# A change to a kernel

A Trainium2 kernel in Tile for eight cores. Each change is traced through the code before it is run; then its result is given, and at the end why.

## The inputs

From the reference program:

~~~python
kernel_name = 'mk_flamingo_gated_d2_seqx_r4_c39691'
~~~

The reference program's inputs, by name, type and shape, before any split over the cores:

~~~text
x: bfloat16 [2, 512, 1024]
ctx_4096: bfloat16 [2, 1024, 1024]
g_xattn: bfloat16 [2]
g_ffn: bfloat16 [2]
L0_xattn_x1_scale: bfloat16 [1]
L0_xattn_x1_zp: bfloat16 [1]
L0_xattn_x2_scale: bfloat16 [1]
L0_xattn_x2_zp: bfloat16 [1]
L0_ffn_W_org: bfloat16 [1024, 1024]
L0_ffn_lora_down: bfloat16 [8, 1024, 64]
L0_ffn_lora_up: bfloat16 [8, 64, 1024]
L0_ffn_lora_keys: bfloat16 [8, 128]
L0_ffn_Wq: bfloat16 [128, 1024]
L1_xattn_Wq: bfloat16 [1024, 1024]
L1_xattn_Wk: bfloat16 [1024, 256]
L1_xattn_Wv: bfloat16 [1024, 256]
L1_xattn_Wo: bfloat16 [1024, 1024]
L1_ffn_gate_w: bfloat16 [1025, 3]
L1_ffn_gate_b: bfloat16 [3]
L1_ffn_w1: bfloat16 [3, 1024, 1024]
L1_ffn_b1: bfloat16 [3, 1024]
L1_ffn_w2: bfloat16 [3, 1024, 1024]
L1_ffn_b2: bfloat16 [3, 1024]
~~~

## The kernel

This version passes the check below.

~~~python
import math
import numpy as np
import concourse.bass as bass
import concourse.tile as tile
from concourse import mybir
from concourse.libnrt import PhysicalAddress
from concourse.kernels.custom_comms import subchip_allgather
from concourse.kernels.custom_comms.operand import DstId, remote_transfer
F32 = mybir.dt.float32
BF = mybir.dt.bfloat16
U8 = mybir.dt.uint8
AF = mybir.ActivationFunctionType
ALU = mybir.AluOpType
AX = mybir.AxisListType
PSUM = bass.MemoryType.PSUM
GROUPS = [list(range(8))]
N_ARMS = subchip_allgather.NODE * (1 if subchip_allgather.plan(4, 0) == subchip_allgather.plan(4, 1) else 4)
D = 1024
KT = 8
HD = 32
def input_shard_spec():
    return {
        "x": ("core_a", ("core_b", "hbm"), None),
        "ctx_4096": ("core_a", None, None),
        "L0_ffn_W_org": (("core_a", "core_b", "hbm"), None),
    }
def kernel(tc, ins, outs):
    nc = tc.nc
    out = outs[0]
    S, V, A, P, T = nc.sync, nc.vector, nc.scalar, nc.gpsimd, nc.tensor
    ident_np = np.eye(128, dtype=np.float32)
    vt = np.zeros((8, 128, 2), np.float32)
    bm = np.zeros((8, 128, 16), np.float32)
    for r in range(8):
        row = (r % 4) * 128 + np.arange(128)
        vl = int(512 * 0.3)
        vt[r, :, 0] = (row < vl) / (vl * 1024.0)
        vt[r, :, 1] = (row >= vl) / ((512 - vl) * 1024.0)
        for R in range(8):
            bm[r, :, R] = float(R // 4 == r // 4)
            bm[r, :, 8 + R] = float(R == 4 * (r // 4))
    ident_d = nc.inline_tensor(ident_np, name="ident_np")
    vt_d = nc.inline_tensor(vt.reshape(8 * 128, 2), name="vt_np")
    bm_d = nc.inline_tensor(bm.reshape(8 * 128, 16), name="bm_np")
    import contextlib
    with contextlib.ExitStack() as es:
        wp = es.enter_context(tc.tile_pool(name="wp", bufs=7))
        cp = es.enter_context(tc.tile_pool(name="cp", bufs=1))
        xp = es.enter_context(tc.tile_pool(name="xp", bufs=2))
        sp = es.enter_context(tc.tile_pool(name="sp", bufs=4))
        p2 = es.enter_context(tc.tile_pool(name="p2", bufs=3, space=PSUM))
        p1 = es.enter_context(tc.tile_pool(name="p1", bufs=2, space=PSUM))
        pid = nc.sync.partition_id()
        pidg = nc.gpsimd.partition_id()
        x_bf = cp.tile([128, D], BF, name="x_bf")
        S.dma_start(out=x_bf[:], in_=ins["x"][0])
        craw = wp.tile([128, KT, D], BF, name="craw", tag="w")
        cv = ins["ctx_4096"][0].rearrange("(k p) n -> p k n", p=128)
        sc_bf = cp.tile([128, 8], BF, name="sc_bf")
        for i, (nm, w) in enumerate(
            (("g_xattn", 2), ("g_ffn", 2), ("L0_xattn_x1_scale", 1), ("L0_xattn_x1_zp", 1),
             ("L0_xattn_x2_scale", 1), ("L0_xattn_x2_zp", 1))
        ):
            c0 = i * 2 if i < 2 else i + 2
            A.dma_start(out=sc_bf[:, c0:c0 + w], in_=ins[nm][None, :].to_broadcast([128, w]))
        for k in range(0, KT, 2):
            S.dma_start(out=craw[:, k:k + 2, :], in_=cv[:, k:k + 2, :])
        early = wp.tile([128, 8 * D], BF, name="early", tag="w")
        early2 = wp.tile([128, 8 * D], BF, name="early2", tag="w")
        wo_raw = early2[:, 4096:5120]
        S.dma_start(out=wo_raw[:], in_=ins["L0_ffn_W_org"][:, :])
        ident = cp.tile([128, 128], BF, name="ident")
        P.dma_start(out=ident[:], in_=ident_d[:, :])
        vtm = cp.tile([128, 2], F32, name="vtm")
        P.dma_start(out=vtm[:], in_=vt_d[bass.ds(pidg * 128, 128), :])
        bmm = cp.tile([128, 16], F32, name="bmm")
        P.dma_start(out=bmm[:], in_=bm_d[bass.ds(pidg * 128, 128), :])
        cown = early[:, 0:2048].rearrange("p (a n) -> p a n", a=2)
        S.dma_start(
            out=cown[:],
            in_=ins["ctx_4096"][0, bass.ds((pid % 4) * 256, 256), :].rearrange("(k p) n -> p k n", p=128),
        )
        wkv = early[:, 2048:6144].rearrange("p (a k n) -> p a k n", a=2, k=KT)
        S.dma_start(out=wkv[:, 0], in_=ins["L1_xattn_Wk"].rearrange("(k p) n -> p k n", p=128))
        S.dma_start(out=wkv[:, 1], in_=ins["L1_xattn_Wv"].rearrange("(k p) n -> p k n", p=128))
        lwq = early2[:, 6144:7168]
        S.dma_start(out=lwq[:], in_=ins["L0_ffn_Wq"][:, :])
        lkeys = cp.tile([8, 128], BF, name="lkeys")
        A.dma_start(out=lkeys[:], in_=ins["L0_ffn_lora_keys"][:, :])
        lora = wp.tile([128, 2, KT, 512], BF, name="lora", tag="w")
        ldv = ins["L0_ffn_lora_down"].rearrange("e (k p) r -> p k e r", p=128)
        for k in range(KT):
            S.dma_start(
                out=lora[:, 0, k, :].rearrange("p (e r) -> p e r", e=8), in_=ldv[:, k]
            )
        lup = lora[:, 1].rearrange("p k n -> p (k n)").rearrange("p (j n) -> p j n", j=4)
        S.dma_start(
            out=lup, in_=ins["L0_ffn_lora_up"].rearrange("e r n -> (e r) n").rearrange("(j p) n -> p j n", p=128)
        )
        gw_bf = cp.tile([128, KT, 3], BF, name="gw_bf")
        A.dma_start(out=gw_bf[:], in_=ins["L1_ffn_gate_w"][0:D, :].rearrange("(k p) n -> p k n", p=128))
        gwl = cp.tile([128, 6], BF, name="gwl")
        A.dma_start(out=gwl[:, 0:3], in_=ins["L1_ffn_gate_w"][D:D + 1, :].to_broadcast([128, 3]))
        A.dma_start(out=gwl[:, 3:6], in_=ins["L1_ffn_gate_b"][None, :].to_broadcast([128, 3]))
        b1T = cp.tile([128, 3, KT], BF, name="b1T")
        for e in range(3):
            A.dma_start(out=b1T[:, e, :], in_=ins["L1_ffn_b1"][e].rearrange("(k p) -> p k", p=128))
        b2 = cp.tile([1, 3, D], BF, name="b2")
        A.dma_start(out=b2[:], in_=ins["L1_ffn_b2"][None, :, :])
        def load_w(name, ap):
            t = wp.tile([128, KT, D], BF, name=name, tag="w")
            S.dma_start(out=t[:], in_=ap)
            return t
        sc = cp.tile([128, 8], F32, name="sc")
        V.tensor_copy(sc[:], sc_bf[:])
        rs = cp.tile([128, 2], F32, name="rs")
        V.reciprocal(rs[:, 0:1], sc[:, 4:5])
        V.reciprocal(rs[:, 1:2], sc[:, 6:7])
        tg = cp.tile([128, 4], F32, name="tg")
        A.activation(tg[:], sc[:, 0:4], AF.Tanh)
        c1 = cp.tile([128, 1], F32, name="c1")
        V.tensor_scalar(c1[:], tg[:, 0:1], sc[:, 4:5], sc[:, 6:7], ALU.mult, ALU.mult)
        nhalf = cp.tile([128, 1], F32, name="nhalf")
        V.memset(nhalf[:], -0.5)
        ones_bf = cp.tile([128, 128], BF, name="ones_bf")
        V.memset(ones_bf[:], 1.0)
        ones_f = cp.tile([1, 128], F32, name="ones_f")
        V.memset(ones_f[:], 1.0)
        K2 = [cp.tile([128, D], BF, name=f"K2_{u}") for u in range(4)]
        V2 = cp.tile([128, KT, 8, HD + 1], BF, name="V2")
        m4z = [cp.tile([128, 4, 128], BF, name=f"m4z{u}") for u in range(4)]
        for u in range(4):
            P.memset(K2[u][32:64, :], 1.0)
            P.memset(K2[u][96:128, :], 1.0)
            P.memset(m4z[u][:], 0.0)
        P.memset(V2[:], 1.0)
        def stats(xt):
            st = sp.tile([128, 2, 6], F32, name="st")
            for i in range(2):
                V.bn_stats(st[:, i, :], xt[:, i * 512:(i + 1) * 512])
            mv = sp.tile([128, 2], F32, name="mv")
            V.bn_aggr(mv[:], st[:])
            ve = sp.tile([128, 1], F32, name="ve")
            V.tensor_scalar(ve[:], mv[:, 1:2], 1e-5, None, ALU.add)
            rstd = sp.tile([128, 1], F32, name="rstd")
            P.tensor_tensor(rstd[:], ve[:], nhalf[:], ALU.pow)
            nmr = sp.tile([128, 1], F32, name="nmr")
            V.tensor_scalar(nmr[:], mv[:, 0:1], rstd[:], -1.0, ALU.mult, ALU.mult)
            return mv, rstd, nmr
        def transpose_to(dst, src_bf, sub=None):
            pt = p1.tile([128, KT, 128], BF, name="pt", tag="b1")
            for k in range(KT):
                T.transpose(pt[:, k, :], src_bf[:, k * 128:(k + 1) * 128], ident[:])
            if sub is None:
                V.tensor_copy(dst[:, 0:4, :], pt[:, 0:4, :])
                A.copy(dst[:, 4:8, :], pt[:, 4:8, :])
            else:
                V.tensor_scalar(dst[:], pt[:], sub, None, ALU.subtract)
        def norm_T(xt, name):
            mv, rstd, nmr = stats(xt)
            h = xp.tile([128, D], BF, name="h")
            V.tensor_scalar(h[:], xt[:], rstd[:], nmr[:], ALU.mult, ALU.add)
            hT = xp.tile([128, KT, 128], BF, name="hT")
            transpose_to(hT, h)
            return hT, rstd, nmr
        _, rstd, nmr = stats(x_bf)
        qa = sp.tile([128, 2], F32, name="qa")
        V.tensor_scalar(qa[:, 0:1], rstd[:], rs[:, 0:1], None, ALU.mult)
        V.tensor_scalar(qa[:, 1:2], nmr[:], rs[:, 0:1], sc[:, 5:6], ALU.mult, ALU.add)
        q1u = cp.tile([128, D], U8, name="q1u")
        V.tensor_scalar(q1u[:], x_bf[:], qa[:, 0:1], qa[:, 1:2], ALU.mult, ALU.add)
        q1b = cp.tile([128, D], BF, name="q1b")
        V.tensor_scalar(q1b[:], q1u[:], sc[:, 5:6], None, ALU.subtract)
        q1T = xp.tile([128, KT, 128], BF, name="hT")
        transpose_to(q1T, q1b)
        q2 = wp.tile([128, KT, D], BF, name="q2", tag="w")
        q2u = early2[:, 0:4096].bitcast(U8).rearrange("p (k n) -> p k n", k=KT)
        for k in range(KT):
            eng = (A, P)[k % 2]
            if eng is A:
                A.activation(q2u[:, k, :], craw[:, k, :], AF.Identity, scale=rs[:, 1:2], bias=sc[:, 7:8])
            else:
                P.tensor_scalar(q2u[:, k, :], craw[:, k, :], rs[:, 1:2], sc[:, 7:8], ALU.mult, ALU.add)
            V.tensor_scalar(q2[:, k, :], q2u[:, k, :], sc[:, 7:8], None, ALU.subtract)
        def gemm(ps, hT, w, first=True, last=True, wsel=None):
            for n in range(2):
                for k in range(KT):
                    T.matmul(ps[:, n * 512:(n + 1) * 512], lhsT=hT[:, k, :], rhs=w(k, n),
                             start=first and k == 0, stop=last and k == KT - 1)
        ps_a = p2.tile([128, D], F32, name="ps_a", tag="b2")
        gemm(ps_a, q1T, lambda k, n: q2[:, k, n * 512:(n + 1) * 512])
        x1 = xp.tile([128, D], F32, name="xres")
        for n in range(2):
            s = slice(n * 512, (n + 1) * 512)
            V.scalar_tensor_tensor(x1[:, s], ps_a[:, s], c1[:], x_bf[:, s], ALU.mult, ALU.add)
        wT = early2[:, 5120:6144].rearrange("p (k n) -> p k n", k=KT)
        transpose_to(wT, wo_raw)
        wTall = wp.tile([128, 8, KT * 128], BF, name="wTall", tag="w")
        with tc.collective(replica_groups=GROUPS, shared_outs=[wTall[:]], sems=1, stream="w") as cc:
            inc = cc.remote_dma_broadcast_einops(
                wTall[:], early2[:, 5120:6144], remote_sem=cc.sems[0], repeat="R p f -> S p R f")
            cc.wait_inc(cc.sems[0], inc, acquire=[wTall[:]])
        wTv = wTall[:].rearrange("p r (k o) -> p r k o", k=KT)
        cT = early[:, 6144:8192].rearrange("p (k n) -> p k n", k=KT)
        for t in range(2):
            pt = p1.tile([128, KT, 128], BF, name="pt", tag="b1")
            for k in range(KT):
                T.transpose(pt[:, k, :], cown[:, t, k * 128:(k + 1) * 128], ident[:])
            A.copy(cT[:, :, t * 128:(t + 1) * 128], pt[:])
        kvo = early2[:, 7168:8192]
        ps_kv = p2.tile([128, 1024], F32, name="ps_kv", tag="b2")
        for g in range(2):
            for k in range(KT):
                T.matmul(ps_kv[:, g * 256:(g + 1) * 256], lhsT=wkv[:, 0, k, g * 128:(g + 1) * 128],
                         rhs=cT[:, k, :], start=k == 0, stop=k == KT - 1)
        for t in range(2):
            for k in range(KT):
                T.matmul(ps_kv[:, 512 + t * 256:512 + (t + 1) * 256], lhsT=cT[:, k, t * 128:(t + 1) * 128],
                         rhs=wkv[:, 1, k, :], start=k == 0, stop=k == KT - 1)
        A.copy(kvo[:], ps_kv[:])
        kvs = cp.tile([128, 4, 1024], BF, name="kvs")
        with tc.collective(replica_groups=GROUPS, shared_outs=[kvs[:]], sems=2, stream="kv") as cc:
            passed = cc.remote_sem_update_broadcast(cc.sems[1]).ins
            for arm in tc.SwitchCoreId([mybir.EngineType.Pool], n=N_ARMS):
                me = subchip_allgather.plan(4, arm.node_id_4 & 1)[arm.pa.phys]
                cc.remote_dma_fused([
                    remote_transfer(
                        dst_ids=[DstId(rid=PhysicalAddress.from_phys(w.dst).rid, pnc=PhysicalAddress.from_phys(w.dst).pnc)],
                        dma_engine_mask=w.engines, remote_sem=cc.sems[0].sem, src=kvo[:], dst=kvs[:, me.rank, :])
                    for w in me.writes])
            cc.wait_inc(cc.sems[0], 16, acquire=[kvs[:]])
            cc.wait_inc(cc.sems[1], passed.remote_sem_inc(), acquire=[kvs[:]])
        for r4 in range(4):
            P.tensor_copy(
                V2[:, 2 * r4:2 * r4 + 2].rearrange("p t v c -> p (t v) c")[:, :, 0:HD],
                kvs[:, r4, 512:1024].rearrange("p (x d) -> p x d", d=HD))
        for g in range(2):
            for a in range(2):
                for i in range(2):
                    P.tensor_copy(
                        K2[2 * g + a][64 * i:64 * i + HD, :].rearrange("p (r c) -> p r c", r=4),
                        kvs[64 * i + 32 * a:64 * i + 32 * a + HD, :, g * 256:(g + 1) * 256])
        pk = p1.tile([128, 64], F32, name="pk", tag="b1")
        pkb = pk[:].bitcast(BF)
        T.transpose(pkb[:, 0:8], lkeys[:], ident[0:8, 0:8])
        kT = cp.tile([128, 8], BF, name="kT")
        V.tensor_copy(kT[:], pkb[:, 0:8])
        pg = p1.tile([128, KT, 8], F32, name="pg", tag="b1")
        for k in range(KT):
            T.matmul(pg[:, k, :], lhsT=lwq[:, k * 128:(k + 1) * 128], rhs=kT[:], start=True, stop=True)
        Gm = cp.tile([128, KT, 8], BF, name="Gm")
        V.tensor_scalar(Gm[:], pg[:], 1.0 / (512.0 * math.sqrt(128.0)), None, ALU.mult)
        h1T, _, _ = norm_T(x1, "h1")
        pr = p1.tile([8, 128], F32, name="pr", tag="b1")
        for k in range(KT):
            T.matmul(pr[:], lhsT=Gm[:, k, :], rhs=h1T[:, k, :], start=k == 0, stop=k == KT - 1)
        pl = cp.tile([8, 1], F32, name="pl")
        V.reduce_sum(pl[:], pr[:], axis=AX.X)
        plall = cp.tile([8, 8, 1], F32, name="plall")
        with tc.collective(replica_groups=GROUPS, shared_outs=[plall[:]], sems=1, stream="s") as cc:
            inc = cc.remote_dma_broadcast_einops(
                plall[:], pl[:], remote_sem=cc.sems[0], repeat="R p f -> S p R f")
            cc.wait_inc(cc.sems[0], inc, acquire=[plall[:]])
        ps_b = p2.tile([128, D], F32, name="ps_b", tag="b2")
        gemm(ps_b, h1T, lambda k, n: wTv[:, 4 * n:4 * n + 4, k, :], last=False)
        pd = p1.tile([128, 4, 128], F32, name="pd", tag="b1")
        for j in range(4):
            for k in range(KT):
                T.matmul(pd[:, j, :], lhsT=lora[:, 0, k, j * 128:(j + 1) * 128], rhs=h1T[:, k, :],
                         start=k == 0, stop=k == KT - 1)
        lg = sp.tile([8, 8], F32, name="lg")
        V.tensor_tensor(lg[:], plall[:, :, 0], bmm[0:8, 0:8], ALU.mult)
        ls = sp.tile([8, 1], F32, name="ls")
        V.reduce_sum(ls[:], lg[:], axis=AX.X)
        identf = cp.tile([8, 8], F32, name="identf")
        V.tensor_copy(identf[:], ident[0:8, 0:8])
        lsb = sp.tile([8, 128], F32, name="lsb")
        V.tensor_copy(lsb[:], ls[:].to_broadcast([8, 128]))
        pc = p1.tile([128, 8], F32, name="pc", tag="b1")
        T.matmul(pc[:], lhsT=lsb[:], rhs=identf[:], start=True, stop=True)
        nmx = sp.tile([128, 1], F32, name="nmx")
        V.tensor_reduce(nmx[:], pc[:], AX.X, ALU.max, negate=True)
        ce = sp.tile([128, 8], F32, name="ce")
        cs = sp.tile([128, 1], F32, name="cs")
        A.activation(ce[:], pc[:], AF.Exp, bias=nmx[:], accum_out=cs[:])
        cr = sp.tile([128, 1], F32, name="cr")
        V.reciprocal(cr[:], cs[:])
        cf = sp.tile([128, 4], F32, name="cf")
        for hh in range(2):
            q = slice(64 * hh, 64 * hh + 64)
            V.tensor_scalar(cf[q, :], ce[q, hh:8:2], cr[q, :], None, ALU.mult)
        hlT = cp.tile([128, 4, 128], BF, name="hlT")
        for j in range(4):
            V.tensor_scalar(hlT[:, j, :], pd[:, j, :], cf[:, j:j + 1], None, ALU.mult)
        for n in range(2):
            for j in range(4):
                T.matmul(ps_b[:, n * 512:(n + 1) * 512], lhsT=hlT[:, j, :], rhs=lup[:, j, n * 512:(n + 1) * 512],
                         start=False, stop=j == 3)
        x2 = xp.tile([128, D], F32, name="xres")
        for n in range(2):
            s = slice(n * 512, (n + 1) * 512)
            V.scalar_tensor_tensor(x2[:, s], ps_b[:, s], tg[:, 2:3], x1[:, s], ALU.mult, ALU.add)
        wq = load_w("wq", ins["L1_xattn_Wq"].rearrange("(k p) n -> p k n", p=128))
        wqp = wp.tile([128, KT, D], BF, name="wqp", tag="w")
        for k in range(KT):
            for g in range(2):
                P.tensor_copy(
                    wqp[:, k, g * 512:(g + 1) * 512].rearrange("p (j l d) -> p j l d", j=4, l=4),
                    wq[:, k, g * 512:(g + 1) * 512].rearrange("p (l j d) -> p j l d", j=4, l=4),
                )
        wo = load_w("wo", ins["L1_xattn_Wo"].rearrange("(k p) n -> p k n", p=128))
        w1 = [load_w(f"w1_{e}", ins["L1_ffn_w1"][e].rearrange("(k p) n -> p k n", p=128)) for e in range(3)]
        w2 = [load_w(f"w2_{e}", ins["L1_ffn_w2"][e].rearrange("(k p) n -> p k n", p=128)) for e in range(3)]
        h2T, _, _ = norm_T(x2, "h2")
        Q2 = [cp.tile([128, 4, 128], BF, name=f"Q2_{u}") for u in range(4)]
        for g in range(2):
            pq = p1.tile([128, 4, 128], F32, name="pq", tag="b1")
            for j in range(4):
                for k in range(KT):
                    T.matmul(pq[:, j, :], lhsT=wqp[:, k, g * 512 + j * 128:g * 512 + (j + 1) * 128], rhs=h2T[:, k, :], start=k == 0, stop=k == KT - 1)
            A.activation(Q2[2 * g][:], pq[:], AF.Copy, scale=HD ** -0.5)
            for i in range(2):
                V.tensor_scalar(Q2[2 * g + 1][64 * i:64 * i + 32], pq[64 * i + 32:64 * i + 64], HD ** -0.5, None, ALU.mult)
        ap_ = es.enter_context(tc.tile_pool(name="attn", bufs=3))
        OT = xp.tile([128, KT, 128], BF, name="hT")
        nms = [cp.tile([128, 4, 2], F32, name=f"nm{u}") for u in range(4)]
        def sub_max(u, j):
            for i in range(2):
                ps = p2.tile([128, D], F32, name="psM", tag="b2")
                for n in range(2):
                    T.matmul(ps[:, n * 512:(n + 1) * 512], lhsT=Q2[u][64 * i:64 * i + 32, j, :],
                             rhs=K2[u][64 * i:64 * i + 32, n * 512:(n + 1) * 512], start=True, stop=True)
                V.tensor_reduce(nms[u][:, j, i:i + 1], ps[:], AX.X, ALU.max, negate=True)
        def put_max(u):
            V.tensor_copy(m4z[u][:, :, 32:128:64], nms[u][:])
            pt = p1.tile([128, 4, 128], F32, name="ptm", tag="b1")
            for j in range(4):
                T.matmul(pt[:, j, :], lhsT=m4z[u][:, j, :], rhs=ident[:], start=True, stop=True)
            for i in range(2):
                V.tensor_copy(Q2[u][64 * i + 32:64 * i + 33], pt[64 * i + 32:64 * i + 33])
        for j in range(4):
            sub_max(0, j)
        put_max(0)
        for u in range(4):
            g, a = u // 2, u % 2
            po = p1.tile([128, 8, HD + 1], F32, name="po", tag="b1")
            pts = [None] * KT
            def pv(kt):
                for i in range(2):
                    for j in range(4):
                        T.matmul(po[:, 4 * i + j, :], lhsT=pts[kt][:, i, j * 128:(j + 1) * 128],
                                 rhs=V2[:, kt, 4 * g + a + 2 * i, :], start=kt + i + j == 0, stop=kt + i + j == KT + 3)
            for kt in range(KT):
                ps = p2.tile([128, 2, 512], F32, name="psS", tag="b2")
                for i in range(2):
                    T.matmul(ps[:, i, :], lhsT=K2[u][64 * i:64 * i + 33, kt * 128:(kt + 1) * 128],
                             rhs=Q2[u][64 * i:64 * i + 33].rearrange("p j q -> p (j q)"), start=True, stop=True)
                pts[kt] = ap_.tile([128, 2, 512], BF, name="PT")
                A.activation(pts[kt][:], ps[:], AF.Exp)
                if kt > 0:
                    pv(kt - 1)
                if u < 3 and kt % 2 == 1:
                    sub_max(u + 1, kt // 2)
            if u < 3:
                put_max(u + 1)
            pv(KT - 1)
            rc = sp.tile([128, 8], F32, name="rc")
            V.reciprocal(rc[:], po[:, :, HD])
            Ou = ap_.tile([128, 8, HD], BF, name="Ou")
            V.tensor_tensor(Ou[:], po[:, :, 0:HD], rc[:, :, None].to_broadcast([128, 8, HD]), ALU.mult)
            pto = p1.tile([128, 2, 128], BF, name="pto", tag="b1")
            for i in range(2):
                T.transpose(pto[:, i, :], Ou[:, 4 * i:4 * i + 4, :].rearrange("p j d -> p (j d)"), ident[:])
            V.tensor_copy(OT[:, 4 * g + a:4 * g + a + 3:2, :], pto[:])
        ps_o = p2.tile([128, D], F32, name="ps_o", tag="b2")
        gemm(ps_o, OT, lambda k, n: wo[:, k, n * 512:(n + 1) * 512])
        x3 = xp.tile([128, D], F32, name="xres")
        for n in range(2):
            s = slice(n * 512, (n + 1) * 512)
            V.scalar_tensor_tensor(x3[:, s], ps_o[:, s], tg[:, 1:2], x2[:, s], ALU.mult, ALU.add)
        h3T, rstd, nmr = norm_T(x3, "h3")
        junk = cp.tile([128, D], BF, name="junk")
        rsum = sp.tile([128, 1], F32, name="rsum")
        A.activation(junk[:], x3[:], AF.Abs, scale=rstd[:], bias=nmr[:], accum_out=rsum[:])
        pgl = p1.tile([128, 3], F32, name="pgl", tag="b1")
        for k in range(KT):
            T.matmul(pgl[:], lhsT=h3T[:, k, :], rhs=gw_bf[:, k, :], start=k == 0, stop=k == KT - 1)
        gwlf = cp.tile([128, 6], F32, name="gwlf")
        V.tensor_copy(gwlf[:], gwl[:])
        glg = sp.tile([128, 3], F32, name="glg")
        V.tensor_tensor(glg[:], pgl[:], gwlf[:, 3:6], ALU.add)
        pst = p1.tile([1, 2], F32, name="pst", tag="b1")
        T.matmul(pst[:], lhsT=rsum[:], rhs=vtm[:], start=True, stop=True)
        pay = cp.tile([8, 8], F32, name="pay")
        V.memset(pay[:], 0.0)
        V.tensor_copy(pay[0:1, 0:2], pst[:])
        V.tensor_copy(pay[0:1, 2:5], glg[0:1, :])
        gall = cp.tile([8, 8, 8], F32, name="gall")
        with tc.collective(replica_groups=GROUPS, shared_outs=[gall[:]], sems=1, stream="s") as cc:
            inc = cc.remote_dma_broadcast_einops(
                gall[:], pay[:], remote_sem=cc.sems[0], repeat="R p f -> S p R f")
            cc.wait_inc(cc.sems[0], inc, acquire=[gall[:]])
        acts = []
        for e, fn in ((0, AF.Tanh), (1, AF.Gelu), (2, AF.Silu)):
            pp_ = p2.tile([128, KT, 128], F32, name="pp_", tag="b2")
            b1f = sp.tile([128, KT], F32, name="b1f")
            V.tensor_copy(b1f[:], b1T[:, e, :])
            aT = cp.tile([128, KT, 128], BF, name=f"aT{e}")
            for f in range(KT):
                for k in range(KT):
                    T.matmul(pp_[:, f, :], lhsT=w1[e][:, k, f * 128:(f + 1) * 128], rhs=h3T[:, k, :],
                             start=k == 0, stop=k == KT - 1)
                A.activation(aT[:, f, :], pp_[:, f, :], fn, bias=b1f[:, f:f + 1])
            acts.append(aT)
        pgb = p1.tile([128, 64], F32, name="pgb", tag="b1")
        T.matmul(pgb[:], lhsT=ones_f[:], rhs=gall[0:1].rearrange("p r f -> p (r f)"), start=True, stop=True)
        gb = sp.tile([128, 8, 8], F32, name="gb")
        V.tensor_copy(gb[:], pgb[:].rearrange("p (r f) -> p r f", r=8))
        vts = sp.tile([128, 5], F32, name="vts")
        tmpg = sp.tile([128, 8], F32, name="tmpg")
        for f in range(5):
            m0 = 0 if f < 2 else 8
            V.tensor_tensor(tmpg[:], gb[:, :, f], bmm[:, m0:m0 + 8], ALU.mult)
            V.reduce_sum(vts[:, f:f + 1], tmpg[:], axis=AX.X)
        rat = sp.tile([128, 1], F32, name="rat")
        V.tensor_scalar(rat[:], vts[:, 0:1], 1e-8, None, ALU.add)
        V.reciprocal(rat[:], rat[:])
        V.tensor_tensor(rat[:], rat[:], vts[:, 1:2], ALU.mult)
        LG = sp.tile([128, 2, 3], F32, name="LG")
        V.scalar_tensor_tensor(LG[:, 0, :], gwlf[:, 0:3], rat[:], glg[:], ALU.mult, ALU.add)
        V.scalar_tensor_tensor(LG[:, 1, :], gwlf[:, 0:3], rat[:], vts[:, 2:5], ALU.mult, ALU.add)
        mx = sp.tile([128, 1], F32, name="mx")
        V.tensor_reduce(mx[:], LG[:, 0, :], AX.X, ALU.max)
        nmx2 = sp.tile([128, 1], F32, name="nmx2")
        V.tensor_scalar(nmx2[:], mx[:], -1.0, None, ALU.mult)
        gs = sp.tile([128, 3], F32, name="gs")
        gsum = sp.tile([128, 1], F32, name="gsum")
        A.activation(gs[:], LG[:, 0, :], AF.Exp, bias=nmx2[:], accum_out=gsum[:])
        gr = sp.tile([128, 1], F32, name="gr")
        V.reciprocal(gr[:], gsum[:])
        V.tensor_scalar(gs[:], gs[:], gr[:], None, ALU.mult)
        v1 = sp.tile([128, 1], F32, name="v1")
        V.tensor_reduce(v1[:], gs[:], AX.X, ALU.max)
        t1 = sp.tile([128, 4], F32, name="t1")
        V.tensor_tensor(t1[:, 0:1], gs[:, 0:1], gs[:, 1:2], ALU.min)
        V.tensor_tensor(t1[:, 1:2], gs[:, 0:1], gs[:, 1:2], ALU.max)
        V.tensor_tensor(t1[:, 2:3], t1[:, 1:2], gs[:, 2:3], ALU.min)
        V.tensor_tensor(t1[:, 3:4], t1[:, 0:1], t1[:, 2:3], ALU.max)
        den = sp.tile([128, 1], F32, name="den")
        V.scalar_tensor_tensor(den[:], v1[:], 1e-8, t1[:, 3:4], ALU.add, ALU.add)
        V.reciprocal(den[:], den[:])
        V.tensor_tensor(den[:], den[:], tg[:, 3:4], ALU.mult)
        wv = sp.tile([128, 2], F32, name="wv")
        V.tensor_tensor(wv[:, 0:1], v1[:], den[:], ALU.mult)
        V.tensor_tensor(wv[:, 1:2], t1[:, 3:4], den[:], ALU.mult)
        gt = sp.tile([128, 3], F32, name="gt")
        V.tensor_tensor(gt[:, 0:1], LG[:, 1, 0:1], LG[:, 1, 1:2], ALU.is_ge)
        V.tensor_tensor(gt[:, 1:2], LG[:, 1, 0:1], LG[:, 1, 2:3], ALU.is_ge)
        V.tensor_tensor(gt[:, 2:3], LG[:, 1, 1:2], LG[:, 1, 2:3], ALU.is_ge)
        rk = sp.tile([128, 3], F32, name="rk")
        V.scalar_tensor_tensor(rk[:, 0:1], gt[:, 0:1], -1.0, gt[:, 1:2], ALU.mult, ALU.subtract)
        V.tensor_scalar(rk[:, 0:1], rk[:, 0:1], 2.0, None, ALU.add)
        V.scalar_tensor_tensor(rk[:, 1:2], gt[:, 0:1], 1.0, gt[:, 2:3], ALU.add, ALU.subtract)
        V.tensor_tensor(rk[:, 2:3], gt[:, 1:2], gt[:, 2:3], ALU.add)
        cgt = sp.tile([128, 2, 3], F32, name="cgt")
        V.tensor_scalar(cgt[:, 0, :], rk[:], 0.0, wv[:, 0:1], ALU.is_equal, ALU.mult)
        V.tensor_scalar(cgt[:, 1, :], rk[:], 1.0, wv[:, 1:2], ALU.is_equal, ALU.mult)
        cg = sp.tile([128, 3], F32, name="cg")
        V.tensor_tensor(cg[:], cgt[:, 0, :], cgt[:, 1, :], ALU.add)
        acc = x3
        ofin = cp.tile([128, D], BF, name="ofin")
        for e in range(3):
            pe = p2.tile([128, D], F32, name="pe", tag="b2")
            for n in range(2):
                s = slice(n * 512, (n + 1) * 512)
                T.matmul(pe[:, s], lhsT=ones_bf[0:1, :], rhs=b2[:, e, s], start=True, stop=False)
                for k in range(KT):
                    T.matmul(pe[:, s], lhsT=acts[e][:, k, :], rhs=w2[e][:, k, s], start=False, stop=k == KT - 1)
            dst = ofin if e == 2 else xp.tile([128, D], F32, name="xres")
            for n in range(2):
                s = slice(n * 512, (n + 1) * 512)
                V.scalar_tensor_tensor(dst[:, s], pe[:, s], cg[:, e:e + 1], acc[:, s], ALU.mult, ALU.add)
            acc = dst
        oall = wp.tile([128, 8, D], BF, name="oall", tag="w")
        with tc.collective(replica_groups=GROUPS, shared_outs=[oall[:]], sems=1, stream="o") as cc:
            inc = cc.remote_dma_broadcast_einops(
                oall[:], ofin[:], remote_sem=cc.sems[0], repeat="R p f -> S p R f")
            cc.wait_inc(cc.sems[0], inc, acquire=[oall[:]])
        S.dma_start(out=out.rearrange("b (r p) n -> p (b r) n", p=128), in_=oall[:])
~~~

## The check

Each version is built for the chip and then run in the instruction-level simulator with its race detector on. The run must end, and the outputs must be finite and agree with the reference within bounds. A version can fail by a data race, a semaphore race, a deadlock, NaN or inf, wrong values, a read of memory that it has not written, or a refusal by the build. The simulator fills memory that was never written with NaN and refuses most reads of bytes that still belong to an earlier tile. Tile gives a tile its slot at its first write; tiles of one tag take their slots in the order in which the code first writes them, while other ready work may be reordered; a deadlock over slots is found when the kernel is built.

## Change 1, to the kernel above

~~~diff
--- before.py
+++ after.py
@@ -18,6 +18,9 @@
 D = 1024
 KT = 8
 HD = 32
+SHIFT = 66.0
+SUM_LO = 1e-30
+SUM_HI = 1e32
 def input_shard_spec():
     return {
         "x": ("core_a", ("core_b", "hbm"), None),
@@ -322,62 +325,87 @@
             for i in range(2):
                 V.tensor_scalar(Q2[2 * g + 1][64 * i:64 * i + 32], pq[64 * i + 32:64 * i + 64], HD ** -0.5, None, ALU.mult)
         ap_ = es.enter_context(tc.tile_pool(name="attn", bufs=3))
-        OT = xp.tile([128, KT, 128], BF, name="hT")
         nms = [cp.tile([128, 4, 2], F32, name=f"nm{u}") for u in range(4)]
-        def sub_max(u, j):
-            for i in range(2):
-                ps = p2.tile([128, D], F32, name="psM", tag="b2")
-                for n in range(2):
-                    T.matmul(ps[:, n * 512:(n + 1) * 512], lhsT=Q2[u][64 * i:64 * i + 32, j, :],
-                             rhs=K2[u][64 * i:64 * i + 32, n * 512:(n + 1) * 512], start=True, stop=True)
-                V.tensor_reduce(nms[u][:, j, i:i + 1], ps[:], AX.X, ALU.max, negate=True)
-        def put_max(u):
-            V.tensor_copy(m4z[u][:, :, 32:128:64], nms[u][:])
+        sums = cp.tile([128, 4, 8], F32, name="sums")
+        x3 = xp.tile([128, D], F32, name="xres")
+        def row_max(u, j, full):
+            if full:
+                for i in range(2):
+                    ps = p2.tile([128, D], F32, name="psM", tag="b2")
+                    for n in range(2):
+                        T.matmul(ps[:, n * 512:(n + 1) * 512], lhsT=Q2[u][64 * i:64 * i + 32, j, :],
+                                 rhs=K2[u][64 * i:64 * i + 32, n * 512:(n + 1) * 512], start=True, stop=True)
+                    V.tensor_reduce(nms[u][:, j, i:i + 1], ps[:], AX.X, ALU.max, negate=True)
+            else:
+                ps = p2.tile([128, 2, 512], F32, name="psM", tag="b2")
+                for i in range(2):
+                    T.matmul(ps[:, i, :], lhsT=Q2[u][64 * i:64 * i + 32, j, :],
+                             rhs=K2[u][64 * i:64 * i + 32].rearrange("p (r c) -> p r c", r=4)[:, :, 0:128],
+                             start=True, stop=True)
+                V.tensor_reduce(nms[u][:, j, :], ps[:], AX.X, ALU.max, negate=True)
+        def put_max(u, shift):
+            V.tensor_scalar(m4z[u][:, :, 32:128:64], nms[u][:], shift, None, ALU.add)
             pt = p1.tile([128, 4, 128], F32, name="ptm", tag="b1")
             for j in range(4):
                 T.matmul(pt[:, j, :], lhsT=m4z[u][:, j, :], rhs=ident[:], start=True, stop=True)
             for i in range(2):
                 V.tensor_copy(Q2[u][64 * i + 32:64 * i + 33], pt[64 * i + 32:64 * i + 33])
-        for j in range(4):
-            sub_max(0, j)
-        put_max(0)
-        for u in range(4):
-            g, a = u // 2, u % 2
-            po = p1.tile([128, 8, HD + 1], F32, name="po", tag="b1")
-            pts = [None] * KT
-            def pv(kt):
+        def attention(full, shift):
+            OT = xp.tile([128, KT, 128], BF, name="hT")
+            for j in range(4):
+                row_max(0, j, full)
+            put_max(0, shift)
+            for u in range(4):
+                g, a = u // 2, u % 2
+                po = p1.tile([128, 8, HD + 1], F32, name="po", tag="b1")
+                pts = [None] * KT
+                def pv(kt):
+                    for i in range(2):
+                        for j in range(4):
+                            T.matmul(po[:, 4 * i + j, :], lhsT=pts[kt][:, i, j * 128:(j + 1) * 128],
+                                     rhs=V2[:, kt, 4 * g + a + 2 * i, :], start=kt + i + j == 0, stop=kt + i + j == KT + 3)
+                for kt in range(KT):
+                    ps = p2.tile([128, 2, 512], F32, name="psS", tag="b2")
+                    for i in range(2):
+                        T.matmul(ps[:, i, :], lhsT=K2[u][64 * i:64 * i + 33, kt * 128:(kt + 1) * 128],
+                                 rhs=Q2[u][64 * i:64 * i + 33].rearrange("p j q -> p (j q)"), start=True, stop=True)
+                    pts[kt] = ap_.tile([128, 2, 512], BF, name="PT")
+                    A.activation(pts[kt][:], ps[:], AF.Exp)
+                    if kt > 0:
+                        pv(kt - 1)
+                    if u < 3 and kt % 2 == 0:
+                        row_max(u + 1, kt // 2, full)
+                    if u < 3 and kt == KT - 1:
+                        put_max(u + 1, shift)
+                pv(KT - 1)
+                V.tensor_copy(sums[:, u, :], po[:, :, HD])
+                rc = sp.tile([128, 8], F32, name="rc")
+                V.reciprocal(rc[:], sums[:, u, :])
+                Ou = ap_.tile([128, 8, HD], BF, name="Ou")
+                V.tensor_tensor(Ou[:], po[:, :, 0:HD], rc[:, :, None].to_broadcast([128, 8, HD]), ALU.mult)
+                pto = p1.tile([128, 2, 128], BF, name="pto", tag="b1")
                 for i in range(2):
-                    for j in range(4):
-                        T.matmul(po[:, 4 * i + j, :], lhsT=pts[kt][:, i, j * 128:(j + 1) * 128],
-                                 rhs=V2[:, kt, 4 * g + a + 2 * i, :], start=kt + i + j == 0, stop=kt + i + j == KT + 3)
-            for kt in range(KT):
-                ps = p2.tile([128, 2, 512], F32, name="psS", tag="b2")
-                for i in range(2):
-                    T.matmul(ps[:, i, :], lhsT=K2[u][64 * i:64 * i + 33, kt * 128:(kt + 1) * 128],
-                             rhs=Q2[u][64 * i:64 * i + 33].rearrange("p j q -> p (j q)"), start=True, stop=True)
-                pts[kt] = ap_.tile([128, 2, 512], BF, name="PT")
-                A.activation(pts[kt][:], ps[:], AF.Exp)
-                if kt > 0:
-                    pv(kt - 1)
-                if u < 3 and kt % 2 == 1:
-                    sub_max(u + 1, kt // 2)
-            if u < 3:
-                put_max(u + 1)
-            pv(KT - 1)
-            rc = sp.tile([128, 8], F32, name="rc")
-            V.reciprocal(rc[:], po[:, :, HD])
-            Ou = ap_.tile([128, 8, HD], BF, name="Ou")
-            V.tensor_tensor(Ou[:], po[:, :, 0:HD], rc[:, :, None].to_broadcast([128, 8, HD]), ALU.mult)
-            pto = p1.tile([128, 2, 128], BF, name="pto", tag="b1")
-            for i in range(2):
-                T.transpose(pto[:, i, :], Ou[:, 4 * i:4 * i + 4, :].rearrange("p j d -> p (j d)"), ident[:])
-            V.tensor_copy(OT[:, 4 * g + a:4 * g + a + 3:2, :], pto[:])
-        ps_o = p2.tile([128, D], F32, name="ps_o", tag="b2")
-        gemm(ps_o, OT, lambda k, n: wo[:, k, n * 512:(n + 1) * 512])
-        x3 = xp.tile([128, D], F32, name="xres")
-        for n in range(2):
-            s = slice(n * 512, (n + 1) * 512)
-            V.scalar_tensor_tensor(x3[:, s], ps_o[:, s], tg[:, 1:2], x2[:, s], ALU.mult, ALU.add)
+                    T.transpose(pto[:, i, :], Ou[:, 4 * i:4 * i + 4, :].rearrange("p j d -> p (j d)"), ident[:])
+                V.tensor_copy(OT[:, 4 * g + a:4 * g + a + 3:2, :], pto[:])
+            ps_o = p2.tile([128, D], F32, name="ps_o", tag="b2")
+            gemm(ps_o, OT, lambda k, n: wo[:, k, n * 512:(n + 1) * 512])
+            for n in range(2):
+                s = slice(n * 512, (n + 1) * 512)
+                V.scalar_tensor_tensor(x3[:, s], ps_o[:, s], tg[:, 1:2], x2[:, s], ALU.mult, ALU.add)
+        attention(False, -SHIFT)
+        okr = sp.tile([128, 2], F32, name="okr")
+        V.tensor_reduce(okr[:, 0:1], sums[:].rearrange("p u x -> p (u x)"), AX.X, ALU.min)
+        V.tensor_reduce(okr[:, 1:2], sums[:].rearrange("p u x -> p (u x)"), AX.X, ALU.max)
+        okf = sp.tile([128, 2], BF, name="okf")
+        V.tensor_scalar(okf[:, 0:1], okr[:, 0:1], SUM_LO, None, ALU.is_ge)
+        V.tensor_scalar(okf[:, 1:2], okr[:, 1:2], SUM_HI, None, ALU.is_le)
+        pok = p1.tile([1, 2], F32, name="pok", tag="b1")
+        T.matmul(pok[:], lhsT=ones_bf[:, 0:1], rhs=okf[:], start=True, stop=True)
+        oki = sp.tile([1, 1], mybir.dt.int32, name="oki")
+        V.reduce_sum(oki[:], pok[:], axis=AX.X)
+        n_ok = nc.values_load(oki[:], min_val=0, max_val=256)
+        with tc.If(n_ok < 256):
+            attention(True, 0.0)
         h3T, rstd, nmr = norm_T(x3, "h3")
         junk = cp.tile([128, D], BF, name="junk")
         rsum = sp.tile([128, 1], F32, name="rsum")
~~~

### Trace

1. The diff, in order.
 - Constants `SHIFT = 66.0`, `SUM_LO = 1e-30`, `SUM_HI = 1e32`.
 - `sums` [128,4,8] F32 in `cp`. The `x3` `tile()` call (tag `xres`) moves above the attention; `OT` (tag `hT`) moves inside `attention`.
 - `row_max` replaces `sub_max`: the full form is kept, and a half form uses `psM` as [128,2,512] (tag `b2`).
 - `put_max` adds `shift` while copying `nms` to `m4z`.
 - `row_max` runs at even `kt`; `put_max` runs at `kt == KT - 1`, before `pv(KT - 1)`.
 - Sums are copied from `po` to `sums`, and the reciprocal reads that copy.
 - `okr`, `okf`, `pok` (tag `b1`), `oki` and `n_ok` are new; `attention(True, 0.0)` runs under `tc.If(n_ok < 256)`.

2. Half form of `row_max`. The key view `rearrange("p (r c) -> p r c", r=4)[:, :, 0:128]` covers columns 0-127, 256-383, 512-639 and 768-895, so 4*128 = 512 moving columns. The output `ps[:, i, :]` is 512 fp32 = 2 KiB, exactly one bank for each `i`. Stationary and moving operands both start at partition 64*i with 32 rows. A 3-D moving operand into a 2-D output matches 4*128 = 512. The reduce over X takes [128,2,512] to [128,2], which fits `nms[u][:, j, :]`. All bytes of `ps` are written before the read.

3. Does a maximum over half the keys break the softmax? Row 32 of `Q2[u]` becomes -(sampled max) - 66, against the ones row of `K2`. The same bf16 value is added to every key of a query, so it cancels on division by the column-`HD` sum. Rounding of a value near 76 is at most 0.25, and at most 0.5 for values between 128 and 256. The sampled maximum itself contributes about e^-66 = 2.2e-29, or 1.3e-29 after a 0.5 error, above `SUM_LO`. Terms above 1e-38 reach about 21 below the maximum, so lost terms are near 1e-9 each. `rc` is at most about 1e29, finite in fp32. On the high side, an unsampled key must exceed the sampled maximum by about 139 before the sum passes 1e32, and by about 154 to overflow. Independent half samples do not plausibly show that gap; 66 keeps wide room both ways.

4. Order within the `u` loop. For u=0: kt=0 gives `row_max(1,0)`, kt=2 gives j=1, kt=4 gives j=2, kt=6 gives j=3; kt=7 calls `put_max(1)`. All four columns of `nms[1]` are written first. For u=3 both guards skip. The Q2 row written is that of u+1, while the score matmuls read u. For odd u, could the row write lose the Q rows? `Q2[2g+1]` rows 64i..64i+31 are written earlier and the put touches only row 64i+32.

5. Tag `b1` (two slots): `po` takes one from its first write in `pv(0)`, `ptm` takes the other and is freed by its two copies, then `pto` takes it after `pv(7)`. For u=1, `po` needs the slot of the previous `po`, freed after `Ou`. No holder waits on its own successor. Tag `b2` has three 4 KiB slots; each `psM` or `psS` has one reader chain. PSUM stays at 6 + 2 = 8 banks.

6. Tag `xres`: `x3` is first written at the end of the first attention, after `x1` and `x2`, whose order is unchanged. `x1`'s last read produced `x2`, so its slot is free. In the second attention `x3` is rewritten from `x2`, which is still live; the next `xres` (e = 0) is written only after the block. Tag `hT`: `OT` takes a slot, `h2T` is freed after the Q matmuls, so a second `OT` finds a slot, and `h3T` follows.

7. Tag `w`: the full pass reads `wo` again. Could `oall` block on it? `w2_2` is the last load before `oall` and needs the slot of `wqp`, released by Q matmuls ahead of the block. `oall` comes after the expert matmuls, when `wo` is free. No cycle.

8. The second pass rewrites `nms`, `m4z`, the Q2 maximum rows, `sums` and `x3`. All are written by the same kinds of tracked instructions, so readers of the first pass precede the writers. If it is skipped, `x3` holds the first result, fully written in both halves. No collective stands inside the branch, so cores that choose differently do not leave a peer waiting.

9. Check chain. `okr` columns come from `sums` [128,32], complete after u=3. `okf` is bf16 0 or 1, exact. `pok` is a [1,2] fp32 product of ones [128,1] and `okf` [128,2]: each entry counts to 128. `oki` is their sum, 256 when every row passes, so `n_ok < 256` is false exactly then, and 0 to 256 are the bounds given. The write goes to SBUF as int32 from an fp32 PSUM input; VectorE computes in fp32 and, as the Trainium skill's VectorE page states, integers are exact below 2^24. Would a builder check object to an int32 sum output? It is a 4-byte output, not a narrow one, and no printed line refuses it; this stays as residual doubt.

10. Engine legality. `V.tensor_copy(sums[:, u, :], po[:, :, HD])` has one PSUM input; the Trainium skill's PSUM page allows at most one tensor input there, and `Ou` also has just one, with `rc` in SBUF. GpSimd gains no PSUM access. `pok` reads operands from partition 0.

11. Space. `sums` is 128 bytes; `okr`, `okf` and `oki` at four buffers of 32 bytes add 384. The `w` tag is 114688 bytes, `cp` about 54 KB, `xp` 16384, `attn` 7680 and `sp` about 8 KB: near 201 KB of about 213 KB, not close.

12. Weighing. No access is left unordered and no slot cycle appears. The riskiest new access is the data-driven branch reading `oki`: it is closed by the bounds 0 to 256 and by `x3` being complete on both paths. The sampled maximum is guarded by the 66 shift and the sum test. The remaining doubt is the integer reduction at the build. The forecast is that the version passes.

Verdict before the run: it passes the check (chance of passing: 73 in 100).

### Result

The version was refused by the build.

~~~text
ValueError: Not accumulating in float32! This might be a precision bug. Fix or silence `with nc.allow_low_precision(reason=...):`
~~~

## Trying a fix

The message refuses an accumulation whose output is not float32. The line that fits is `V.reduce_sum(oki[:], pok[:], axis=AX.X)`: it adds the two fp32 counts of `pok` and writes the sum into `oki`, declared `mybir.dt.int32`. The change added both lines. Step 9 raised this doubt and left it open; the exactness of sums up to 256 does not matter to a rule on the output dtype. The other new reductions write the F32 tiles `okr` and `nms`, and the `okf` lines are elementwise, so the slip stands once. The branch still needs an integer for `nc.values_load`. A repair can therefore sum in float32 and convert afterwards; making `oki` itself float would hand float bits to the load, and silencing the message would step round the check.

~~~diff
--- before.py
+++ after.py
@@ -403,5 +403,7 @@
         T.matmul(pok[:], lhsT=ones_bf[:, 0:1], rhs=okf[:], start=True, stop=True)
         oki = sp.tile([1, 1], mybir.dt.int32, name="oki")
-        V.reduce_sum(oki[:], pok[:], axis=AX.X)
+        oks = sp.tile([1, 1], F32, name="oks")
+        V.reduce_sum(oks[:], pok[:], axis=AX.X)
+        V.tensor_copy(oki[:], oks[:])
         n_ok = nc.values_load(oki[:], min_val=0, max_val=256)
         with tc.If(n_ok < 256):
~~~

The sum now lands in a float32 tile, and the copy only converts a whole number from 0 to 256 to int32, which is exact. The new tile adds four buffers of 32 bytes in `sp`, 128 bytes per partition, against about 12 KB free. What the refusal may have hidden is the later part: `nc.values_load`, the tiles opened inside `tc.If`, and the values of the sampled pass. The slot traces hold there, so passing is likelier than not. Chance of passing: 72 in 100.

The patched version passed the check.

The run confirms the accumulation into int32 as the fault: only the sum's destination and a converting copy changed, and the build accepts it. The patch cures the fault for the check and gives up no part of the change, at the price of one tiny tile and one copy. The pass does not show whether any core took the branch with `attention(True, 0.0)`, and the patched version was not run on a chip.

## Why change 1 failed

The rule comes from the message: a summing reduction must accumulate in float32 unless `nc.allow_low_precision` is given. The build judges the declared type of the destination, whatever the size of the sum. Before the change every `V.reduce_sum` in the kernel wrote an F32 tile (`pl`, `ls`, and `vts` from `tmpg`), so the rule was always met.

On a chip. The build refuses this version, so no program exists and nothing reaches a chip.

The trace in hindsight. Step 9 failed. It reached the right line and asked, "Would a builder check object to an int32 sum output?" It then answered "It is a 4-byte output, not a narrow one, and no printed line refuses it". That took the check to be about width, and let the absence of a printed rule shrink the question to a residual doubt. The exactness of VectorE integers below 2^24 answers whether the value is right, not whether the builder accepts the type.

The int32 destination, set beside the F32 destinations of the sums already in the kernel, was a visible difference that deserved more weight. Step 12 kept the doubt but still forecast a pass.

The patched version keeps the branch and the sampled maximum unchanged. Its pass is consistent with the shift arithmetic of step 3 and the slot orders of steps 5 to 7, though it does not test each of them alone.

To carry over. When a change adds a summing reduction, check the destination's dtype against the builder's float32 accumulation check: without `nc.allow_low_precision`, int32 is refused as well, even for a small exact count. The patched version sums into F32 and converts with a separate copy.
